# A change to a kernel

A Trainium2 kernel in Tile for eight cores. Each change is traced through the code before it is run; then its result is given, and at the end why.

## The inputs

From the reference program:

~~~python
kernel_name = 'mk_vit_tower_cls_d1_tok_img512_r4_086c2f'
~~~

The reference program's inputs, by name, type and shape, before any split over the cores:

~~~text
x: bfloat16 [64, 2, 104, 104]
cls_tok: bfloat16 [1, 1, 128]
L0_tok_gamma: bfloat16 [10, 104, 104]
L0_tok_beta: bfloat16 [10, 104, 104]
L0_tok_W: bfloat16 [128, 10, 8, 8]
L0_tok_b: bfloat16 [128]
L0_attn_Wq: bfloat16 [128, 128]
L0_attn_Wk: bfloat16 [128, 128]
L0_attn_Wv: bfloat16 [128, 128]
L0_attn_memory0: bfloat16 [128, 128]
L0_ffn_W: bfloat16 [7, 160, 160]
L0_ffn_b: bfloat16 [7, 160]
~~~

## The kernel

This version passes the check below.

~~~python
from concourse import mybir
import concourse.bass as bass
import concourse.tile as tile
import numpy as np
import ml_dtypes
from concourse.replica_groups import logical_to_physical_core_id, CoreAddress, get_dma_mask_from_physical
BF = mybir.dt.bfloat16
F32 = mybir.dt.float32
AL = mybir.AluOpType
AF = mybir.ActivationFunctionType
G = [list(range(8))]
AX = mybir.AxisListType.X
CH = [(0, 4), (4, 7), (7, 11), (11, 13)]
HALF = [(0, 7), (7, 13)]
PIECES = [(0, 7), (7, 13)]
GO = [0, 3, 4, 1, 2]
NPIX = 10.0 * 104 * 104
def input_shard_spec():
    return {}
def _consts():
    bf = ml_dtypes.bfloat16
    ca = np.zeros((128, 288), dtype=bf)
    for p in range(128):
        ca[p, p] = 1
    for s in range(2):
        for b in range(64):
            ca[64 * s + b, 128 + 2 * b + s] = 1
    for g in range(5):
        for c in range(2):
            for s in range(2):
                ca[g * 4 + c * 2 + s, 256 + c * 10 + g * 2 + s] = 1
    cb = np.zeros((128, 976), dtype=bf)
    for q in range(4):
        for k in range(2):
            for s in range(2):
                cb[q * 4 + k * 2 + s, (2 * q + s) * 64:(2 * q + s) * 64 + 64] = 1
    for p in range(128):
        cb[p, 512 + p % 64] = 1
        cb[p, 512 + 64 + p % 64] = 1
    cen = np.eye(128) - 1.0 / 128
    cb[:, 640:768] = cen.astype(bf)
    for b in range(64):
        cb[b, 768 + b] = 1
    cb[:, 832] = 1.0 / 128
    for q in range(4):
        for s in range(2):
            cb[:, 836 + q * 4 + s] = -1
            cb[:, 852 + q * 4 + 2 + s] = 1
    for q in range(16):
        for sx in range(2):
            cb[0, 896 + q * 4 + 2 + sx] = 1
    for c in range(2):
        for i in range(8):
            for j in range(8):
                px = c * 64 + i * 8 + j
                h = 0 if i < 4 else 1
                cb[px, 960 + h] = 1
                if j < 4:
                    cb[px, 960 + 4 + 2 + h] = 1
                else:
                    cb[px, 960 + 8 + 2 + h] = 1
    ct = np.zeros((8, 128, 144), dtype=bf)
    gm = np.ones((8, 128, 5, 13, 2), dtype=bf)
    for r in range(8):
        sr = min(2 * r, 11)
        for s in range(2):
            row = sr + s
            ok = (r <= 5) or (r == 6 and s == 1)
            for half in range(2):
                w = 1.0 if (row == 0 and half == 0) or (row == 12 and half == 1) else 2.0
                ct[r, 64 * s:64 * s + 64, half] = (1 + 2 * w) if ok else 0
                ct[r, 64 * s:64 * s + 64, 2 + half] = -w if ok else 0
            ct[r, 64 * s:64 * s + 64, 4] = 0.0 if ok else 1e30
            for c in range(2):
                for i in range(8):
                    for j in range(8):
                        px = c * 64 + i * 8 + j
                        for g in range(1, 5):
                            down = g >= 3
                            right = g in (2, 4)
                            if down and row == 0 and i < 4:
                                gm[r, px, g, :, s] = 0
                            if (not down) and row == 12 and i >= 4:
                                gm[r, px, g, :, s] = 0
                            if (not right) and j < 4:
                                gm[r, px, g, 0, s] = 0
                            if right and j >= 4:
                                gm[r, px, g, 12, s] = 0
    ct[:, :, 6:136] = gm.reshape(8, 128, 130)
    for r in range(8):
        ct[r, :, 136:136 + r] = 1
    return ca, cb, ct
def kernel(tc, ins, outs):
    nc = tc.nc
    out = outs[0]
    V, S, P, T = nc.vector, nc.scalar, nc.gpsimd, nc.tensor
    ET = mybir.EngineType
    ca_np, cb_np, ct_np = _consts()
    cad = nc.inline_tensor(ca_np, name="cad")
    cbd = nc.inline_tensor(cb_np, name="cbd")
    ctd = nc.inline_tensor(ct_np, name="ctd")
    with tc.sbuf_pool(name="sbuf", bufs=1) as pool, tc.psum_pool(name="pa", bufs=3) as ppa, tc.psum_pool(name="pb", bufs=3) as ppb, tc.psum_pool(name="pm", bufs=2) as pm:
        def sb(shape, dt, name):
            return pool.tile(shape, dt, name=name)
        def A(shape, dt, name):
            return ppa.tile(shape, dt, name=name, tag="a")
        def B(shape, dt, name):
            return ppb.tile(shape, dt, name=name, tag="b")
        def M(shape, dt, name):
            return pm.tile(shape, dt, name=name, tag="m")
        x = ins["x"][:, :, :, :].rearrange("b c i j -> b c (i j)")
        gb_in = [ins[n][:, :, :].rearrange("g i j -> g (i j)") for n in ("L0_tok_gamma", "L0_tok_beta")]
        xs = [sb([128, 8 + 1664 + 8], BF, f"xs{c}") for c in range(2)]
        xm = [t[:, 8:8 + 1664] for t in xs]
        wz = sb([128, 512], BF, "wz")
        gmr = [sb([20, 832], BF, f"gmr{k}") for k in range(2)]
        ca = sb([128, 288], BF, "ca")
        cb = sb([128, 976], BF, "cb")
        ct = sb([128, 144], BF, "ct")
        mi = sb([128, 7, 128], BF, "mi")
        W = sb([128, 640], BF, "W")
        W3 = sb([128, 4, 128], BF, "W3")
        brow = sb([1, 128], BF, "brow")
        ccol = sb([128, 1], BF, "ccol")
        crow = sb([64, 128], BF, "crow")
        wsq = sb([1, 2], F32, "wsq")
        sta = sb([128, 8, 2], F32, "sta")
        Sall = sb([128, 8, 128], BF, "Sall")
        oa = sb([128, 8, 13, 128], BF, "oa")
        o = sb([128, 13, 128], BF, "o")
        GX = {ET.PE, ET.Activation, ET.DVE, ET.Pool, ET.SP}
        def img(c, off, n):
            v = x[:, c, 0:n]
            return bass.AP(v.tensor, v.offset + off, [list(v.ap[0]), [1, n]])
        ncol = len(PIECES)
        with tc.collective(replica_groups=G, shared_outs=[sta[:], Sall[:], oa[:]], sems=2 + 2 * ncol) as cc, tc.manual_schedule(engines=GX):
            sems = cc.sems
            V.memset(xs[0][0:64, 0:424], 0.0)
            V.memset(xs[0][64:128, 0:8], 0.0)
            V.memset(xs[1][64:128, 1256:1680], 0.0)
            V.memset(xs[1][0:64, 1672:1680], 0.0)
            V.memset(xs[1][:, 0:8], 0.0)
            V.memset(xs[0][:, 1672:1680], 0.0)
            V.memset(wz[:], 0.0)
            for arm in tc.SwitchCoreId([ET.SP, ET.Activation], n=128):
                r = arm.logical % 8
                r0 = min(2 * r, 11) * 832
                D = nc.sync.dma_start
                D(out=xm[0][64:128], in_=img(0, r0 + 416, 1664))
                S.dma_start(out=gmr[0][:], in_=gb_in[0][:, r0:r0 + 1664].rearrange("g (s f) -> g s f", s=2))
                if r == 0:
                    D(out=xm[0][0:64, 416:1664], in_=img(0, r0, 1248))
                else:
                    D(out=xm[0][0:64], in_=img(0, r0 - 416, 1664))
                D(out=xm[1][0:64], in_=img(1, r0 - 416, 1664))
                n1 = 1248 if r >= 6 else 1664
                D(out=xm[1][64:128, 0:n1], in_=img(1, r0 + 416, n1))
                D(out=ct[:], in_=ctd[r])
                D(out=W[:], in_=ins["L0_tok_W"][:, :, :, :].rearrange("e c i j -> e (c i j)"))
                D(out=gmr[1][:], in_=gb_in[1][:, r0:r0 + 1664].rearrange("g (s f) -> g s f", s=2))
            P.dma_start(out=ca[:], in_=cad[:])
            nc.sync.dma_start(out=cb[:], in_=cbd[:])
            for i, n in enumerate(["L0_attn_Wq", "L0_attn_Wk", "L0_attn_Wv", "L0_attn_memory0"]):
                nc.sync.dma_start(out=W3[:, (0, 1, 3, 2)[i]], in_=ins[n][:, :])
            P.dma_start(out=crow[:], in_=ins["cls_tok"][0, :, :].broadcast_to([64, 128]))
            gt = sb([128, 5, 16, 2, 2], BF, "gt")
            V.memset(wsq[:], 1.0)
            eps7 = sb([128, 1], F32, "eps7")
            V.memset(eps7[:], 1e-7)
            V.memset(gt[:], 0.0)
            dum = M([128, 512], F32, "dum")
            def warm(n):
                for k in range(n):
                    T.matmul(dum[:], wz[:, 0:128], wz[:], start=True, stop=True)
            warm(7)
            S.activation(wsq[:, 1:2], wsq[:, 0:1], AF.Sqrt)
            ident = ca[:, 0:128]
            perm = ca[:, 128:256]
            selc = [ca[0:20, 256:266], ca[0:20, 266:276]]
            mk = cb[0:16, 0:512].rearrange("p (q b) -> p q b", b=64)
            cen = cb[:, 640:768]
            d64 = cb[:, 768:832]
            o128 = cb[:, 832:833]
            selk = [cb[:, 836:852], cb[:, 852:868]]
            krow = cb[0:1, 896:960]
            wcol = cb[:, 960:972].rearrange("p (k f) -> p k f", k=3)
            pf = sb([128, 8], F32, "pf")
            cf = sb([128, 128], F32, "cf")
            xp = sb([128, 13, 128], BF, "xp")
            xq = [sb([128, 14, 128], BF, f"xq{a}") for a in range(2)]
            def relay(eng, dst, w0, w1, row0, col0, c):
                n = w1 - w0
                base = 8 + row0 * 104 + col0 + 8 * w0
                src = xs[c][:, base:base + 7 * 104 + 8 * n]
                src = bass.AP(src.tensor, src.offset, [list(src.ap[0]), [8, n], [104, 8], [1, 8]])
                d = dst[:, w0:w1, 64 * c:64 * c + 64].rearrange("p w (i j) -> p w i j", i=8)
                (S.copy if eng is S else eng.tensor_copy)(d, src)
            gmx = [sb([20, 13, 64], BF, f"gmx{k}") for k in range(2)]
            def grelay(eng, k):
                eng.tensor_copy(gmx[k][:].rearrange("p w (i j) -> p w i j", j=8), gmr[k][:].rearrange("p (i w j) -> p w i j", i=8, w=13))
            gps = []
            def gtrans(k):
                g = M([128, 13, 10], F32, f"gps{k}")
                for j in range(13):
                    for c in range(2):
                        T.matmul(g[64 * c:64 * c + 64, j], gmx[k][:, j], selc[c], start=True, stop=True)
                gps.append(g)
            gtm = sb([128, 5, 13, 2], BF, "gtm")
            def gview(k):
                return gps[k][:].rearrange("p j (g s) -> p g j s", s=2)
            st = sb([128, 2, 6], F32, "st")
            sqx = sb([128, 2, 128], BF, "sqx")
            (a0, b0), (a1, b1) = HALF
            grelay(P, 0)
            gtrans(0)
            warm(4)
            cls = sb([128, 64], BF, "cls")
            cst = sb([64, 8], F32, "cst")
            cj = sb([64, 128], F32, "cj")
            accs = sb([128, 2, 4], F32, "accs")
            junk = sb([128, 416], BF, "junk")
            for c in range(2):
                relay(V, xp, a0, b0, 4, 0, c)
                relay(V, xq[0], a0, b0 + 1, 0, -4, c)
                relay(V, xq[1], a0, b0 + 1, 8, -4, c)
                if c == 0:
                    relay(V, xp, a1, b1, 4, 0, c)
                    relay(P, xq[0], a1 + 1, b1 + 1, 0, -4, c)
                    relay(P, xq[1], a1 + 1, b1 + 1, 8, -4, c)
                    P.dma_start(out=brow[:], in_=ins["L0_tok_b"][:].unsqueeze(0))
                else:
                    relay(P, xp, a1, b1, 4, 0, c)
                    relay(P, xq[0], a1 + 1, b1 + 1, 0, -4, c)
                    relay(P, xq[1], a1 + 1, b1 + 1, 8, -4, c)
                for h in range(2):
                    v = xs[c][:, 8 + 416 + 416 * h:8 + 832 + 416 * h]
                    S.activation(junk[:], v, AF.Copy, accum_out=accs[:, 0, 2 * c + h:2 * c + h + 1])
                    S.activation(junk[:], v, AF.Square, accum_out=accs[:, 1, 2 * c + h:2 * c + h + 1])
                if c == 0:
                    S.copy(gt[:, :, 0:13, 0, :], gview(0))
            V.tensor_tensor(gtm[:], gview(0), ct[:, 6:136].rearrange("p (g j s) -> p g j s", g=5, s=2), AL.mult)
            S.activation(sqx[:, 0:2], xp[:, 0:13:12], AF.Square)
            grelay(P, 1)
            P.dma_start(out=ccol[:], in_=ins["cls_tok"][0, :, :].rearrange("o e -> e o"), allow_slow_non_contiguous=True)
            gx = sb([128, 5, 13, 64, 2], BF, "gx")
            def trans(h, al, which, d):
                a, b = HALF[h]
                n = b - a
                if which == 0:
                    d[0] = al([128, n, 64, 2], BF, f"pe{h}")
                    for k in range(n):
                        T.matmul(d[0][:, k], xp[:, a + k], perm, is_transpose=True)
                else:
                    q = which - 1
                    d[which] = al([128, n + 1, 64, 2], BF, f"p{q}{h}")
                    for k in range(n + 1):
                        T.matmul(d[which][:, k], xq[q][:, a + k], perm, is_transpose=True)
            def srcs(h, d):
                n = HALF[h][1] - HALF[h][0]
                return [d[0][:, 0:n], d[2][:, 0:n], d[2][:, 1:n + 1], d[1][:, 0:n], d[1][:, 1:n + 1]]
            def gam(h, srcs, g):
                a, b = HALF[h]
                V.tensor_tensor(gx[:, g, a:b], srcs[g], gtm[:, g, a:b].unsqueeze(2).broadcast_to([128, b - a, 64, 2]), AL.mult)
            SS = sb([128, 2, 2, 128], BF, "SS")
            cv = [None] * 4
            def conv(c, al, gs):
                a, b = CH[c]
                if cv[c] is None:
                    cv[c] = al([128, b - a, 128], F32, f"cv{c}")
                for g in gs:
                    T.matmul(cv[c][:].rearrange("p j t -> p (j t)"), WT[:, g], gx[:, g, a:b].rearrange("p j b s -> p j s b"), start=(g == GO[0]), stop=False)
            d0, d1 = {}, {}
            WT = sb([128, 5, 128], BF, "WT")
            WX = sb([128, 2, 128], BF, "WX")
            MP = sb([128, 2, 128], BF, "MP")
            McT, P0cT = MP[:, 0], MP[:, 1]
            WvT = sb([128, 128], BF, "WvT")
            Y = sb([128, 2, 128], BF, "Y")
            Y2 = sb([128, 128], BF, "Y2")
            GT = sb([128, 64], BF, "GT")
            GB = sb([16, 4, 128], BF, "GB")
            vcl = sb([1, 128], BF, "vcl")
            ucl = sb([128, 64], BF, "ucl")
            scl = sb([128, 128], BF, "scl")
            ocl = sb([64, 128], BF, "ocl")
            h2c = sb([64, 128], F32, "h2c")
            ch = sb([64, 4], F32, "ch")
            cjk = sb([64, 128], F32, "cjk")
            tot = sb([128, 2], F32, "tot")
            ms = sb([128, 10], F32, "ms")
            dg = sb([128, 2, 64], BF, "dg")
            srow = sb([16, 64], BF, "srow")
            St = sb([16, 8, 64], BF, "St")
            for q in range(3):
                trans(0, A, q, d0)
            s0 = srcs(0, d0)
            wps = M([128, 5, 128], BF, "wps")
            for g in range(5):
                T.matmul(wps[:, g], W[:, 128 * g:128 * g + 128], ident, is_transpose=True)
            for q in range(3):
                trans(1, B, q, d1)
            s1 = srcs(1, d1)
            gtrans(1)
            tx = M([128, 2, 2, 128], F32, "tx")
            for q in range(2):
                T.matmul(tx[:, 0, q], xp[:, 12 * q], ident, start=True, stop=True)
            for q in range(2):
                T.matmul(tx[:, 1, q], sqx[:, q], ident, start=True, stop=True)
            S.copy(WT[:], wps[:])
            S.copy(gt[:, :, 0:13, 1, :], gview(1))
            S.copy(SS[:], tx[:])
            tps = M([128, 2, 128], BF, "tps")
            T.matmul(tps[:, 0], W3[:, 2], ident, is_transpose=True)
            T.matmul(tps[:, 1], W3[:, 3], ident, is_transpose=True)
            S.copy(WX[:], tps[:])
            sf = M([128, 2, 4], F32, "sf")
            for k in range(2):
                for q in range(2):
                    T.matmul(sf[:, k], SS[:, k, q], wcol[:, q + 1], start=(q == 0), stop=(q == 1))
            for g in GO:
                gam(0, s0, g)
            V.tensor_copy(pf[:], ct[:, 0:8])
            V.tensor_tensor(st[:, :, 0:4].rearrange("p k (c h) -> p k c h", c=2), accs[:].rearrange("p k (c h) -> p k c h", c=2), pf[:, 0:2].unsqueeze(1).unsqueeze(1).broadcast_to([128, 2, 2, 2]), AL.mult)
            V.tensor_tensor(st[:, :, 4:6], sf[:, :, 2:4], pf[:, 2:4].unsqueeze(1).broadcast_to([128, 2, 2]), AL.mult)
            sp = sb([128, 2], F32, "sp")
            V.tensor_reduce(sp[:], st[:], AX, AL.add)
            cc.remote_dma_broadcast_einops(sta[:], sp[:], remote_sem=sems[0], repeat="R p f -> S p R f")
            gam(1, s1, GO[0])
            gam(1, s1, GO[1])
            S.activation(cj[:], crow[:], AF.Copy, scale=1.0 / 128, accum_out=cst[:, 2:3])
            S.activation(cj[:], crow[:], AF.Square, accum_out=cst[:, 1:2])
            P.tensor_scalar(cf[:], cb[:, 512:640], 1.0 / NPIX, None, AL.mult)
            P.tensor_tensor(cst[:, 4:5], cst[:, 2:3], cst[:, 2:3], AL.mult)
            P.tensor_scalar(cst[:, 3:4], cst[:, 1:2], 1.0 / 128, 1e-5, AL.mult, AL.add)
            P.tensor_tensor(cst[:, 5:6], cst[:, 3:4], cst[:, 4:5], AL.subtract)
            P.tensor_copy(cls[:], ccol[:].broadcast_to([128, 64]))
            P.tensor_tensor(mi[:], ident.unsqueeze(1).broadcast_to([128, 7, 128]), ct[:, 136:143].unsqueeze(2).broadcast_to([128, 7, 128]), AL.mult)
            GTp = M([128, 64], F32, "GTp")
            for g in range(5):
                T.matmul(GTp[:], WT[:, g], gt[:, g].rearrange("p j k s -> p (j k s)"), start=(g == 0), stop=False)
            T.matmul(GTp[:], brow[:], krow, start=False, stop=True)
            S.copy(GT[:], GTp[:])
            conv(0, A, GO)
            mps = M([128, 2, 128], F32, "mps")
            T.matmul(mps[:, 0], W3[:, 0], W3[:, 1], start=True, stop=True)
            T.matmul(mps[:, 1], W3[:, 0], WX[:, 0], start=True, stop=True)
            S.copy(Y[:], mps[:])
            GBp = M([16, 4, 128], BF, "GBp")
            for c, (a, b) in enumerate(CH):
                T.matmul(GBp[:, c], GT[:, 4 * a:4 * a + 16], ident, is_transpose=True)
            S.copy(GB[:], GBp[:])
            conv(1, A, GO)
            mp2 = M([128, 3, 128], F32, "mp2")
            T.matmul(mp2[:, 0], Y[:, 0], cen, start=True, stop=True)
            T.matmul(mp2[:, 1], cen, Y[:, 1], start=True, stop=True)
            T.matmul(mp2[:, 2], cen, WX[:, 1], start=True, stop=True)
            S.copy(Y2[:], mp2[:, 0])
            S.copy(P0cT, mp2[:, 1])
            S.activation(WvT[:], mp2[:, 2], AF.Copy, scale=0.01)
            cc.wait_inc(sems[0], 16, acquire=[sta[:]])
            gam(1, s1, GO[2])
            V.tensor_reduce(tot[:], sta[:].rearrange("p r k -> p k r"), AX, AL.add)
            sps = M([128, 512], F32, "sps")
            T.matmul(sps[:, 0:2], cf[:], tot[:], start=True, stop=True)
            S.activation(ms[:, 8:9], sps[:, 0:1], AF.Square)
            S.activation(ms[:, 2:3], sps[:, 1:2], AF.Identity, bias=eps7[:])
            S.copy(ms[:, 0:1], sps[:, 0:1])
            S.activation(ms[:, 1:2], ms[:, 8:9], AF.Sqrt, bias=ms[:, 2:3], scale=-1.0)
            conv(2, A, GO[0:2])
            conv(3, B, GO[0:2])
            gam(1, s1, GO[3])
            V.tensor_scalar(dg[:, 0], d64, ms[:, 0:1], None, AL.mult)
            V.tensor_scalar(dg[:, 1], d64, ms[:, 1:2], None, AL.mult)
            mp3 = M([128, 128], F32, "mp3")
            T.matmul(mp3[:], Y2[:], cen, start=True, stop=True)
            S.copy(McT, mp3[:])
            for k in range(2):
                T.matmul(sps[0:16, 64:128], selk[k], dg[:, k], start=(k == 0), stop=(k == 1))
            S.copy(srow[:], sps[0:16, 64:128])
            conv(2, A, GO[2:4])
            conv(3, B, GO[2:4])
            gam(1, s1, GO[4])
            V.tensor_tensor(St[:], mk, srow[:].unsqueeze(1).broadcast_to([16, 8, 64]), AL.mult)
            V.tensor_tensor(ms[:, 3:4], ms[:, 1:2], ms[:, 1:2], AL.mult)
            V.reciprocal(cst[:, 5:6], cst[:, 5:6])
            V.scalar_tensor_tensor(ms[:, 5:6], ms[:, 3:4], 1e-5, pf[:, 4:5], AL.mult, AL.add)
            V.reciprocal(ms[:, 7:8], ms[:, 3:4])
            epc = ms[:, 5:6]
            P.tensor_scalar(cst[:, 6:7], cst[:, 5:6], 64.0, None, AL.mult)
            conv(2, A, GO[4:5])
            conv(3, B, GO[4:5])
            T.matmul(sps[0:1, 128:256], ccol[:], WvT[:], start=True, stop=True)
            T.matmul(sps[:, 256:320], McT, cls[:], start=True, stop=True)
            hX = sb([128, 13, 128], BF, "hX")
            Ux = sb([128, 13, 128], BF, "Ux")
            sq = sb([128, 13, 128], BF, "sq")
            ht = sb([128, 13, 128], BF, "ht")
            hz = sb([128, 13, 128], BF, "hz")
            vv = sb([128, 13, 128], BF, "vv")
            t1 = sb([128, 13], F32, "t1")
            t2 = sb([128, 13], F32, "t2")
            e2 = sb([128, 13], F32, "e2")
            vs = sb([128, 13], F32, "vs")
            rsd = sb([128, 13], F32, "rsd")
            zd = sb([128, 13], F32, "zd")
            Fb = sb([128, 3, 2, 128], BF, "Fb")
            St_b = sb([128, 128], BF, "St_b")
            T0b = sb([128, 128], BF, "T0b")
            def corr(c):
                n = CH[c][1] - CH[c][0]
                T.matmul(cv[c][:].rearrange("p j t -> p (j t)"), GB[:, c], St[:, 0:2 * n], start=False, stop=True)
            corr(0)
            corr(1)
            corr(2)
            corr(3)
            stp = B([128, 2, 13], F32, "stp")
            vp = [None] * 4
            tp = [None] * 2
            def tok(c):
                a, b = CH[c]
                for j in range(a, b):
                    T.matmul(tp[c // 2][:, j - CH[c // 2 * 2][0]], hX[:, j], ident, is_transpose=True)
                for j in range(a, b):
                    T.matmul(vp[c][:, j - a], hX[:, j], WvT[:], start=True, stop=True)
            def stats(c):
                a, b = CH[c]
                for j in range(a, b):
                    T.matmul(stp[:, 0, j:j + 1], hX[:, j], o128, start=True, stop=True)
                for j in range(a, b):
                    T.matmul(stp[:, 1, j:j + 1], sq[:, j], o128, start=True, stop=True)
            def chain(a, b):
                V.tensor_copy(t1[:, a:b], stp[:, 0, a:b])
                V.tensor_tensor(t1[:, a:b], t1[:, a:b], t1[:, a:b], AL.mult)
                V.scalar_tensor_tensor(t2[:, a:b], stp[:, 1, a:b], epc, t1[:, a:b], AL.add, AL.subtract)
                V.reciprocal(vs[:, a:b], t2[:, a:b])
            def vsc(c):
                a, b = CH[c]
                V.tensor_tensor(vv[:, a:b], vp[c][:], vs[:, a:b].unsqueeze(2).broadcast_to([128, b - a, 128]), AL.mult)
            def hte(eng, c):
                a, b = CH[c]
                q0 = CH[c // 2 * 2][0]
                (S.copy if eng is S else V.tensor_copy)(ht[:, a:b], tp[c // 2][:, a - q0:b - q0])
            def facc(c):
                a, b = CH[c]
                for j in range(a, b):
                    for s in range(2):
                        T.matmul(Fp[s][:], ht[64 * s:64 * s + 64, j], vv[64 * s:64 * s + 64, j], start=(j == 0), stop=(j == b - 1), skip_group_check=True)
            def uproj(c, al):
                a, b = CH[c]
                up = al([128, b - a, 128], F32, f"up{c}")
                T.matmul(up[:].rearrange("p j t -> p (j t)"), McT, hX[:, a:b].rearrange("p j t -> p (j t)"), start=True, stop=True)
                return up
            def hxe(eng, c):
                a, b = CH[c]
                (S.copy if eng is S else V.tensor_copy)(hX[:, a:b], cv[c][:])
            def sqe(eng, c):
                a, b = CH[c]
                if eng is S:
                    S.activation(sq[:, a:b], cv[c][:], AF.Square)
                else:
                    eng.tensor_tensor(sq[:, a:b], hX[:, a:b], hX[:, a:b], AL.mult)
            hxe(S, 0)
            hxe(V, 2)
            sqe(S, 0)
            tp[0] = A([128, 7, 128], BF, "tpA")
            vp[0] = A([128, 4, 128], F32, "vp0")
            hxe(S, 1)
            sqe(S, 1)
            tok(0)
            stats(0)
            hxe(V, 3)
            sqe(V, 2)
            sqe(V, 3)
            vp[1] = A([128, 3, 128], F32, "vp1")
            tok(1)
            stats(1)
            hte(S, 0)
            hte(S, 1)
            chain(0, 7)
            tp[1] = B([128, 6, 128], BF, "tpB")
            vp[2] = B([128, 4, 128], F32, "vp2")
            tok(2)
            stats(2)
            vsc(0)
            hte(S, 2)
            S.activation(vcl[:], sps[0:1, 128:256], AF.Copy, scale=cst[0:1, 6:7])
            S.copy(ucl[:], sps[:, 256:320])
            S.activation(cst[:, 7:8], cst[:, 5:6], AF.Sqrt)
            T.matmul(sps[:, 384:512], crow[0:1], vcl[:], start=True, stop=True)
            S.copy(scl[:], sps[:, 384:512])
            Fp = [M([128, 128], F32, f"Fp{s}") for s in range(2)]
            vp[3] = A([128, 2, 128], F32, "vp3")
            tok(3)
            stats(3)
            facc(0)
            vsc(1)
            chain(7, 13)
            hte(S, 3)
            S.copy(Fb[:, 0, 0], Fp[0][:])
            S.copy(Fb[:, 0, 1], Fp[1][:])
            facc(1)
            vsc(2)
            S.copy(Fb[:, 1, 0], Fp[0][:])
            S.copy(Fb[:, 1, 1], Fp[1][:])
            up0 = uproj(0, A)
            up1 = uproj(1, A)
            vsc(3)
            facc(2)
            S.copy(Fb[:, 2, 0], Fp[0][:])
            S.copy(Fb[:, 2, 1], Fp[1][:])
            facc(3)
            S.copy(T0b[:], Fp[0][:])
            V.tensor_tensor(St_b[:], Fp[1][:], T0b[:], AL.add)
            cc.remote_dma_broadcast_einops(Sall[:], St_b[:], remote_sem=sems[1], repeat="R p f -> S p R f")
            S.copy(Ux[:, 0:4], up0[:])
            V.tensor_copy(Ux[:, 4:7], up1[:])
            up2 = uproj(2, B)
            up3 = uproj(3, B)
            S.copy(Ux[:, 7:11], up2[:])
            V.tensor_copy(Ux[:, 11:13], up3[:])
            S.activation(rsd[:], vs[:], AF.Sqrt)
            S.activation(zd[:], t2[:], AF.Sqrt, scale=ms[:, 7:8])
            for j in range(9, 13):
                P.tensor_scalar(hz[:, j], ht[:, j], zd[:, j:j + 1], None, AL.mult)
            V.tensor_tensor(hz[:, 0:9], ht[:, 0:9], zd[:, 0:9].unsqueeze(2).broadcast_to([128, 9, 128]), AL.mult)
            pos = [None] * 4
            offm = {}
            scal = [A, A, A]
            def scores(c, grp, eng):
                a, b = CH[c]
                n = b - a
                ncols = sum(n - jj for jj in grp) * 64
                scp = A([128, ncols], F32, f"scp{c}_{grp[0]}")
                scs = sb([128, ncols], BF, f"scs{c}_{grp[0]}")
                off = 0
                for jj in grp:
                    w = (n - jj) * 64
                    for s in range(2):
                        T.matmul(scp[64 * s:64 * s + 64, off:off + w], hX[:, a + jj, 64 * s:64 * s + 64], Ux[:, a + jj:b, 64 * s:64 * s + 64], start=True, stop=True)
                    for q in range(jj, n):
                        offm[(c, jj, q)] = (scs, off + 64 * (q - jj))
                    off += w
                (S.copy if eng is S else V.tensor_copy)(scs[:], scp[:])
            def base_(c, al):
                a, b = CH[c]
                n = b - a
                po = al([128, n, 128], F32, f"po{c}")
                pos[c] = po
                for j in range(n):
                    T.matmul(po[:, j], hX[:, a + j], P0cT, start=(j == 0), stop=False)
            def fbase(c):
                a, b = CH[c]
                for j in range(b - a):
                    for s in range(2):
                        T.matmul(pos[c][64 * s:64 * s + 64, j], Ux[:, a + j, 64 * s:64 * s + 64], Fb[:, c - 1, s], start=False, stop=False)
            def apply_(c):
                a, b = CH[c]
                for j in range(b - a):
                    for jj in range(j + 1):
                        scs, off = offm[(c, jj, j)]
                        for s in range(2):
                            T.matmul(pos[c][64 * s:64 * s + 64, j], scs[64 * s:64 * s + 64, off:off + 64], vv[64 * s:64 * s + 64, a + jj], start=False, stop=False)
            def resid(c):
                a, b = CH[c]
                T.matmul(pos[c][:].rearrange("p j t -> p (j t)"), ident, hz[:, a:b].rearrange("p j t -> p (j t)"), start=False, stop=False)
            scores(0, [0, 1], S)
            scores(0, [2, 3], V)
            scores(1, [0, 1, 2], S)
            base_(0, B)
            base_(1, B)
            base_(2, B)
            fbase(1)
            fbase(2)
            scores(2, [0, 1], V)
            scores(2, [2, 3], S)
            scores(3, [0, 1], V)
            apply_(0)
            apply_(1)
            pxp = M([128, 128], F32, "pxp")
            T.matmul(pxp[:], ident, scl[:], start=True, stop=False)
            cc.wait_inc(sems[1], 16, acquire=[Sall[:]])
            for k in range(7):
                T.matmul(pxp[:], mi[:, k], Sall[:, k], start=False, stop=(k == 6))
            Pb = sb([128, 2, 128], BF, "Pb")
            S.copy(Pb[:, 0], pxp[:])
            V.tensor_tensor(Pb[:, 1], pxp[:], T0b[:], AL.add)
            V.tensor_scalar(e2[:], t2[:], 1.28e-3, None, AL.mult)
            bn = sb([128, 13, 6], F32, "bn")
            f = sb([128, 8, 13], F32, "f")
            def pfin(c):
                a, b = CH[c]
                for j in range(b - a):
                    for s in range(2):
                        T.matmul(pos[c][64 * s:64 * s + 64, j], Ux[:, a + j, 64 * s:64 * s + 64], Pb[:, s], start=False, stop=(j == b - a - 1))
            def bstat(c):
                a, b = CH[c]
                for j in range(b - a):
                    V.bn_stats(bn[:, a + j], pos[c][:, j])
            sm = sb([128, 13, 2], F32, "sm")
            def small(a, b):
                q = slice(a, b)
                V.tensor_tensor(sm[:, q], bn[:, q, 1:3], bn[:, q, 4:6], AL.add)
                V.tensor_tensor(f[:, 1, q], bn[:, q, 1], bn[:, q, 4], AL.subtract)
                V.tensor_tensor(f[:, 3, q], sm[:, q, 1], e2[:, q], AL.add)
                V.scalar_tensor_tensor(f[:, 1, q], f[:, 1, q], 32.0, f[:, 1, q], AL.mult, AL.mult)
                V.tensor_tensor(f[:, 3, q], f[:, 3, q], f[:, 1, q], AL.add)
                V.reciprocal(f[:, 3, q], f[:, 3, q])
                S.activation(f[:, 4, q], f[:, 3, q], AF.Sqrt, scale=128.0)
            def small2(a, b):
                q = slice(a, b)
                V.scalar_tensor_tensor(f[:, 5, q], sm[:, q, 0], -0.5, f[:, 4, q], AL.mult, AL.mult)
                V.tensor_tensor(f[:, 4, q], f[:, 4, q], rsd[:, q], AL.add)
            def fin(c, engs):
                a, b = CH[c]
                for j in range(b - a):
                    A_, B_ = f[:, 4, a + j:a + j + 1], f[:, 5, a + j:a + j + 1]
                    if engs[j] is S:
                        S.activation(o[:, a + j], pos[c][:, j], AF.Identity, bias=B_, scale=A_)
                    else:
                        V.tensor_scalar(o[:, a + j], pos[c][:, j], A_, B_, AL.mult, AL.add)
            resid(0)
            pfin(0)
            resid(1)
            pfin(1)
            bstat(0)
            small(0, 4)
            bstat(1)
            small2(0, 4)
            fin(0, [S, S, S, V])
            small(4, 7)
            base_(3, A)
            fbase(3)
            apply_(2)
            apply_(3)
            resid(2)
            pfin(2)
            resid(3)
            pfin(3)
            bstat(2)
            small2(4, 7)
            fin(1, [S, S, V])
            bstat(3)
            small(7, 13)
            small2(7, 13)
            fin(2, [S, V, S, V])
            fin(3, [S, V])
            cp2 = M([64, 128], F32, "cp2")
            T.matmul(cp2[:], cls[:], P0cT, start=True, stop=False)
            T.matmul(cp2[:], ucl[:], scl[:], start=False, stop=True)
            V.scalar_tensor_tensor(h2c[:], cp2[:], cst[:, 7:8], crow[:], AL.mult, AL.add, accum_out=ch[:, 0:1])
            S.activation(cjk[:], h2c[:], AF.Square, accum_out=ch[:, 1:2])
            V.tensor_scalar(ch[:, 0:2], ch[:, 0:2], 1.0 / 128, None, AL.mult)
            V.tensor_tensor(ch[:, 2:3], ch[:, 0:1], ch[:, 0:1], AL.mult)
            V.scalar_tensor_tensor(ch[:, 1:2], ch[:, 1:2], 1e-5, ch[:, 2:3], AL.add, AL.subtract)
            V.reciprocal(ch[:, 1:2], ch[:, 1:2])
            S.activation(ch[:, 2:3], ch[:, 1:2], AF.Sqrt)
            V.scalar_tensor_tensor(ch[:, 3:4], ch[:, 0:1], -1.0, ch[:, 2:3], AL.mult, AL.mult)
            V.tensor_scalar(ch[:, 2:3], ch[:, 2:3], 1.0, None, AL.add)
            V.tensor_scalar(ocl[:], h2c[:], ch[:, 2:3], ch[:, 3:4], AL.mult, AL.add)
            outv = out[:, :, :]
            for arm in tc.SwitchCoreId([ET.Pool, ET.SP], n=128):
                me = arm.logical % 8
                base = arm.logical - me
                tgt = logical_to_physical_core_id(base, 0)
                if me == 0:
                    cc.wait_entry_barrier(synchronizes=[oa[:]])
                    def store(eng, src, r, a, b):
                        if r == 6:
                            eng.dma_start(out=outv[:, 157 + a:157 + b, :], in_=src[64:128, a:b])
                            return
                        t0 = 1 + 26 * r
                        dst = outv[:, t0:t0 + 26, :].rearrange("b (s t) e -> s b t e", s=2)[:, :, a:b, :].rearrange("s b t e -> s b (t e)")
                        eng.dma_start(out=dst, in_=src[:, a:b].rearrange("p t e -> p (t e)"))
                    for k, (a, b) in enumerate(PIECES):
                        store(nc.sync, o, 0, a, b)
                        for far in range(2):
                            rs = [1, 2, 3] if not far else [4, 5, 6]
                            tot_inc = 0
                            for r in rs:
                                m = get_dma_mask_from_physical(logical_to_physical_core_id(base + r, 0), tgt)
                                tot_inc += bin(m).count("1")
                            cc.wait_inc(sems[2 + 2 * k + far], tot_inc, acquire=[oa[:, rs[0]:rs[-1] + 1, a:b]])
                            for r in rs:
                                store(nc.sync if r % 2 else P, oa[:, r], r, a, b)
                    nc.sync.dma_start(out=outv[:, 0, :], in_=ocl[:])
                elif me <= 6:
                    far = 1 if me >= 4 else 0
                    myp = logical_to_physical_core_id(arm.logical, 0)
                    pa = CoreAddress.from_physical(tgt)
                    mask = get_dma_mask_from_physical(myp, tgt)
                    for k, (a, b) in enumerate(PIECES):
                        cc.remote_dma(oa[:, me, a:b], o[:, a:b], remote_sem=sems[2 + 2 * k + far], pid=pa.pnc, routing_id=pa.rid, dma_engine_mask=mask)
~~~

## The check

Each version is built for the chip and then run in the instruction-level simulator with its race detector on. The run must end, and the outputs must be finite and agree with the reference within bounds. A version can fail by a data race, a semaphore race, a deadlock, NaN or inf, wrong values, a read of memory that it has not written, or a refusal by the build. The simulator fills memory that was never written with NaN and refuses most reads of bytes that still belong to an earlier tile. Tile gives a tile its slot at its first write; tiles of one tag take their slots in the order in which the code first writes them, while other ready work may be reordered; a deadlock over slots is found when the kernel is built.

## Change 1, to the kernel above

~~~diff
--- before.py
+++ after.py
@@ -200,14 +200,15 @@
                 eng.tensor_copy(gmx[k][:].rearrange("p w (i j) -> p w i j", j=8), gmr[k][:].rearrange("p (i w j) -> p w i j", i=8, w=13))
             gps = []
             def gtrans(k):
-                g = M([128, 13, 10], F32, f"gps{k}")
+                gf = M([128, 160], F32, f"gps{k}")
+                g = gf[:, 0:130].rearrange("p (j k) -> p j k", k=10)
                 for j in range(13):
                     for c in range(2):
                         T.matmul(g[64 * c:64 * c + 64, j], gmx[k][:, j], selc[c], start=True, stop=True)
-                gps.append(g)
+                gps.append((g, gf))
             gtm = sb([128, 5, 13, 2], BF, "gtm")
             def gview(k):
-                return gps[k][:].rearrange("p j (g s) -> p g j s", s=2)
+                return gps[k][0].rearrange("p j (g s) -> p g j s", s=2)
             st = sb([128, 2, 6], F32, "st")
             sqx = sb([128, 2, 128], BF, "sqx")
             (a0, b0), (a1, b1) = HALF
@@ -219,6 +220,7 @@
             cj = sb([64, 128], F32, "cj")
             accs = sb([128, 2, 4], F32, "accs")
             junk = sb([128, 416], BF, "junk")
+            junkv = sb([128, 416], BF, "junkv")
             for c in range(2):
                 relay(V, xp, a0, b0, 4, 0, c)
                 relay(V, xq[0], a0, b0 + 1, 0, -4, c)
@@ -232,14 +234,17 @@
                     relay(P, xp, a1, b1, 4, 0, c)
                     relay(P, xq[0], a1 + 1, b1 + 1, 0, -4, c)
                     relay(P, xq[1], a1 + 1, b1 + 1, 8, -4, c)
+                if c == 1:
+                    S.activation(sqx[:, 0:2], xp[:, 0:13:12], AF.Square)
                 for h in range(2):
                     v = xs[c][:, 8 + 416 + 416 * h:8 + 832 + 416 * h]
-                    S.activation(junk[:], v, AF.Copy, accum_out=accs[:, 0, 2 * c + h:2 * c + h + 1])
-                    S.activation(junk[:], v, AF.Square, accum_out=accs[:, 1, 2 * c + h:2 * c + h + 1])
+                    i = 2 * c + h
+                    if c == 0:
+                        V.tensor_scalar(junkv[:], v, 1.0, 0.0, AL.mult, AL.add, accum_out=accs[:, 0, i:i + 1])
+                    S.activation(junk[:], v, AF.Square, accum_out=accs[:, 1, i:i + 1])
                 if c == 0:
                     S.copy(gt[:, :, 0:13, 0, :], gview(0))
             V.tensor_tensor(gtm[:], gview(0), ct[:, 6:136].rearrange("p (g j s) -> p g j s", g=5, s=2), AL.mult)
-            S.activation(sqx[:, 0:2], xp[:, 0:13:12], AF.Square)
             grelay(P, 1)
             P.dma_start(out=ccol[:], in_=ins["cls_tok"][0, :, :].rearrange("o e -> e o"), allow_slow_non_contiguous=True)
             gx = sb([128, 5, 13, 64, 2], BF, "gx")
@@ -297,26 +302,30 @@
             wps = M([128, 5, 128], BF, "wps")
             for g in range(5):
                 T.matmul(wps[:, g], W[:, 128 * g:128 * g + 128], ident, is_transpose=True)
-            for q in range(3):
-                trans(1, B, q, d1)
-            s1 = srcs(1, d1)
-            gtrans(1)
             tx = M([128, 2, 2, 128], F32, "tx")
             for q in range(2):
                 T.matmul(tx[:, 0, q], xp[:, 12 * q], ident, start=True, stop=True)
             for q in range(2):
                 T.matmul(tx[:, 1, q], sqx[:, q], ident, start=True, stop=True)
+            for q in range(3):
+                trans(1, B, q, d1)
+            s1 = srcs(1, d1)
+            gtrans(1)
+            sf = gps[1][1][:, 130:138].rearrange("p (k f) -> p k f", k=2)
             S.copy(WT[:], wps[:])
+            S.copy(SS[:], tx[:])
+            for h in range(2):
+                v = xs[1][:, 8 + 416 + 416 * h:8 + 832 + 416 * h]
+                S.activation(junk[:], v, AF.Copy, accum_out=accs[:, 0, 2 + h:3 + h])
             S.copy(gt[:, :, 0:13, 1, :], gview(1))
-            S.copy(SS[:], tx[:])
             tps = M([128, 2, 128], BF, "tps")
             T.matmul(tps[:, 0], W3[:, 2], ident, is_transpose=True)
             T.matmul(tps[:, 1], W3[:, 3], ident, is_transpose=True)
             S.copy(WX[:], tps[:])
-            sf = M([128, 2, 4], F32, "sf")
             for k in range(2):
                 for q in range(2):
                     T.matmul(sf[:, k], SS[:, k, q], wcol[:, q + 1], start=(q == 0), stop=(q == 1))
+            conv(0, A, GO[0:3])
             for g in GO:
                 gam(0, s0, g)
             V.tensor_copy(pf[:], ct[:, 0:8])
@@ -327,12 +336,7 @@
             cc.remote_dma_broadcast_einops(sta[:], sp[:], remote_sem=sems[0], repeat="R p f -> S p R f")
             gam(1, s1, GO[0])
             gam(1, s1, GO[1])
-            S.activation(cj[:], crow[:], AF.Copy, scale=1.0 / 128, accum_out=cst[:, 2:3])
-            S.activation(cj[:], crow[:], AF.Square, accum_out=cst[:, 1:2])
             P.tensor_scalar(cf[:], cb[:, 512:640], 1.0 / NPIX, None, AL.mult)
-            P.tensor_tensor(cst[:, 4:5], cst[:, 2:3], cst[:, 2:3], AL.mult)
-            P.tensor_scalar(cst[:, 3:4], cst[:, 1:2], 1.0 / 128, 1e-5, AL.mult, AL.add)
-            P.tensor_tensor(cst[:, 5:6], cst[:, 3:4], cst[:, 4:5], AL.subtract)
             P.tensor_copy(cls[:], ccol[:].broadcast_to([128, 64]))
             P.tensor_tensor(mi[:], ident.unsqueeze(1).broadcast_to([128, 7, 128]), ct[:, 136:143].unsqueeze(2).broadcast_to([128, 7, 128]), AL.mult)
             GTp = M([128, 64], F32, "GTp")
@@ -340,7 +344,7 @@
                 T.matmul(GTp[:], WT[:, g], gt[:, g].rearrange("p j k s -> p (j k s)"), start=(g == 0), stop=False)
             T.matmul(GTp[:], brow[:], krow, start=False, stop=True)
             S.copy(GT[:], GTp[:])
-            conv(0, A, GO)
+            conv(0, A, GO[3:5])
             mps = M([128, 2, 128], F32, "mps")
             T.matmul(mps[:, 0], W3[:, 0], W3[:, 1], start=True, stop=True)
             T.matmul(mps[:, 1], W3[:, 0], WX[:, 0], start=True, stop=True)
@@ -349,6 +353,11 @@
             for c, (a, b) in enumerate(CH):
                 T.matmul(GBp[:, c], GT[:, 4 * a:4 * a + 16], ident, is_transpose=True)
             S.copy(GB[:], GBp[:])
+            S.activation(cj[:], crow[:], AF.Copy, scale=1.0 / 128, accum_out=cst[:, 2:3])
+            S.activation(cj[:], crow[:], AF.Square, accum_out=cst[:, 1:2])
+            P.tensor_tensor(cst[:, 4:5], cst[:, 2:3], cst[:, 2:3], AL.mult)
+            P.tensor_scalar(cst[:, 3:4], cst[:, 1:2], 1.0 / 128, 1e-5, AL.mult, AL.add)
+            P.tensor_tensor(cst[:, 5:6], cst[:, 3:4], cst[:, 4:5], AL.subtract)
             conv(1, A, GO)
             mp2 = M([128, 3, 128], F32, "mp2")
             T.matmul(mp2[:, 0], Y[:, 0], cen, start=True, stop=True)
@@ -359,6 +368,7 @@
             S.activation(WvT[:], mp2[:, 2], AF.Copy, scale=0.01)
             cc.wait_inc(sems[0], 16, acquire=[sta[:]])
             gam(1, s1, GO[2])
+            gam(1, s1, GO[3])
             V.tensor_reduce(tot[:], sta[:].rearrange("p r k -> p k r"), AX, AL.add)
             sps = M([128, 512], F32, "sps")
             T.matmul(sps[:, 0:2], cf[:], tot[:], start=True, stop=True)
@@ -368,7 +378,7 @@
             S.activation(ms[:, 1:2], ms[:, 8:9], AF.Sqrt, bias=ms[:, 2:3], scale=-1.0)
             conv(2, A, GO[0:2])
             conv(3, B, GO[0:2])
-            gam(1, s1, GO[3])
+            gam(1, s1, GO[4])
             V.tensor_scalar(dg[:, 0], d64, ms[:, 0:1], None, AL.mult)
             V.tensor_scalar(dg[:, 1], d64, ms[:, 1:2], None, AL.mult)
             mp3 = M([128, 128], F32, "mp3")
@@ -379,7 +389,6 @@
             S.copy(srow[:], sps[0:16, 64:128])
             conv(2, A, GO[2:4])
             conv(3, B, GO[2:4])
-            gam(1, s1, GO[4])
             V.tensor_tensor(St[:], mk, srow[:].unsqueeze(1).broadcast_to([16, 8, 64]), AL.mult)
             V.tensor_tensor(ms[:, 3:4], ms[:, 1:2], ms[:, 1:2], AL.mult)
             V.reciprocal(cst[:, 5:6], cst[:, 5:6])
@@ -413,7 +422,8 @@
             corr(1)
             corr(2)
             corr(3)
-            stp = B([128, 2, 13], F32, "stp")
+            stb = B([128, 512], F32, "stb")
+            stp = stb[:, 0:26].rearrange("p (k j) -> p k j", k=2)
             vp = [None] * 4
             tp = [None] * 2
             def tok(c):
@@ -429,8 +439,7 @@
                 for j in range(a, b):
                     T.matmul(stp[:, 1, j:j + 1], sq[:, j], o128, start=True, stop=True)
             def chain(a, b):
-                V.tensor_copy(t1[:, a:b], stp[:, 0, a:b])
-                V.tensor_tensor(t1[:, a:b], t1[:, a:b], t1[:, a:b], AL.mult)
+                S.activation(t1[:, a:b], stp[:, 0, a:b], AF.Square)
                 V.scalar_tensor_tensor(t2[:, a:b], stp[:, 1, a:b], epc, t1[:, a:b], AL.add, AL.subtract)
                 V.reciprocal(vs[:, a:b], t2[:, a:b])
             def vsc(c):
@@ -445,6 +454,10 @@
                 for j in range(a, b):
                     for s in range(2):
                         T.matmul(Fp[s][:], ht[64 * s:64 * s + 64, j], vv[64 * s:64 * s + 64, j], start=(j == 0), stop=(j == b - 1), skip_group_check=True)
+            def tacc(c):
+                a, b = CH[c]
+                for j in range(a, b):
+                    T.matmul(Tp[:], ht[:, j], vv[:, j], start=(j == 0), stop=(j == 12))
             def uproj(c, al):
                 a, b = CH[c]
                 up = al([128, b - a, 128], F32, f"up{c}")
@@ -459,81 +472,72 @@
                     S.activation(sq[:, a:b], cv[c][:], AF.Square)
                 else:
                     eng.tensor_tensor(sq[:, a:b], hX[:, a:b], hX[:, a:b], AL.mult)
-            hxe(S, 0)
-            hxe(V, 2)
-            sqe(S, 0)
+            for c in range(4):
+                if c == 3:
+                    pass
+                hxe(S, c)
+            for c in range(3):
+                sqe(V, c)
+            sqe(P, 3)
             tp[0] = A([128, 7, 128], BF, "tpA")
             vp[0] = A([128, 4, 128], F32, "vp0")
-            hxe(S, 1)
-            sqe(S, 1)
             tok(0)
             stats(0)
-            hxe(V, 3)
-            sqe(V, 2)
-            sqe(V, 3)
             vp[1] = A([128, 3, 128], F32, "vp1")
             tok(1)
             stats(1)
+            chain(0, 7)
             hte(S, 0)
             hte(S, 1)
-            chain(0, 7)
             tp[1] = B([128, 6, 128], BF, "tpB")
             vp[2] = B([128, 4, 128], F32, "vp2")
             tok(2)
+            vp[3] = stb[:, 256:512].rearrange("p (j e) -> p j e", j=2)
+            tok(3)
             stats(2)
+            stats(3)
             vsc(0)
+            chain(7, 13)
             hte(S, 2)
+            hte(S, 3)
+            Tp = M([128, 128], F32, "Tp")
+            tacc(0)
+            up0 = uproj(0, A)
+            vsc(1)
+            vsc(2)
+            tacc(1)
+            for j in (11, 12):
+                S.activation(vv[:, j], vp[3][:, j - 11], AF.Copy, scale=vs[:, j:j + 1])
+            tacc(2)
+            tacc(3)
+            S.copy(St_b[:], Tp[:])
+            cc.remote_dma_broadcast_einops(Sall[:], St_b[:], remote_sem=sems[1], repeat="R p f -> S p R f")
+            up1 = uproj(1, A)
+            up2 = uproj(2, A)
+            V.tensor_copy(Ux[:, 0:4], up0[:])
+            up3 = uproj(3, A)
+            S.activation(zd[:], t2[:], AF.Sqrt, scale=ms[:, 7:8])
+            S.copy(Ux[:, 4:7], up1[:])
+            V.tensor_copy(Ux[:, 7:11], up2[:])
+            S.copy(Ux[:, 11:13], up3[:])
+            for j in range(9, 13):
+                P.tensor_scalar(hz[:, j], ht[:, j], zd[:, j:j + 1], None, AL.mult)
             S.activation(vcl[:], sps[0:1, 128:256], AF.Copy, scale=cst[0:1, 6:7])
             S.copy(ucl[:], sps[:, 256:320])
-            S.activation(cst[:, 7:8], cst[:, 5:6], AF.Sqrt)
             T.matmul(sps[:, 384:512], crow[0:1], vcl[:], start=True, stop=True)
             S.copy(scl[:], sps[:, 384:512])
-            Fp = [M([128, 128], F32, f"Fp{s}") for s in range(2)]
-            vp[3] = A([128, 2, 128], F32, "vp3")
-            tok(3)
-            stats(3)
-            facc(0)
-            vsc(1)
-            chain(7, 13)
-            hte(S, 3)
-            S.copy(Fb[:, 0, 0], Fp[0][:])
-            S.copy(Fb[:, 0, 1], Fp[1][:])
-            facc(1)
-            vsc(2)
-            S.copy(Fb[:, 1, 0], Fp[0][:])
-            S.copy(Fb[:, 1, 1], Fp[1][:])
-            up0 = uproj(0, A)
-            up1 = uproj(1, A)
-            vsc(3)
-            facc(2)
-            S.copy(Fb[:, 2, 0], Fp[0][:])
-            S.copy(Fb[:, 2, 1], Fp[1][:])
-            facc(3)
-            S.copy(T0b[:], Fp[0][:])
-            V.tensor_tensor(St_b[:], Fp[1][:], T0b[:], AL.add)
-            cc.remote_dma_broadcast_einops(Sall[:], St_b[:], remote_sem=sems[1], repeat="R p f -> S p R f")
-            S.copy(Ux[:, 0:4], up0[:])
-            V.tensor_copy(Ux[:, 4:7], up1[:])
-            up2 = uproj(2, B)
-            up3 = uproj(3, B)
-            S.copy(Ux[:, 7:11], up2[:])
-            V.tensor_copy(Ux[:, 11:13], up3[:])
-            S.activation(rsd[:], vs[:], AF.Sqrt)
-            S.activation(zd[:], t2[:], AF.Sqrt, scale=ms[:, 7:8])
-            for j in range(9, 13):
-                P.tensor_scalar(hz[:, j], ht[:, j], zd[:, j:j + 1], None, AL.mult)
-            V.tensor_tensor(hz[:, 0:9], ht[:, 0:9], zd[:, 0:9].unsqueeze(2).broadcast_to([128, 9, 128]), AL.mult)
             pos = [None] * 4
             offm = {}
             scal = [A, A, A]
-            def scores(c, grp, eng):
-                a, b = CH[c]
-                n = b - a
-                ncols = sum(n - jj for jj in grp) * 64
-                scp = A([128, ncols], F32, f"scp{c}_{grp[0]}")
-                scs = sb([128, ncols], BF, f"scs{c}_{grp[0]}")
+            def scores(grps, eng):
+                ncols = sum((CH[c][1] - CH[c][0] - jj) * 64 for c, jj in grps)
+                nm = f"{grps[0][0]}_{grps[0][1]}"
+                scp = A([128, ncols], F32, f"scp{nm}")
+                scs = sb([128, ncols], BF, f"scs{nm}")
                 off = 0
-                for jj in grp:
+                for c, jj in grps:
+                    a, b = CH[c]
+                    n = b - a
                     w = (n - jj) * 64
                     for s in range(2):
                         T.matmul(scp[64 * s:64 * s + 64, off:off + w], hX[:, a + jj, 64 * s:64 * s + 64], Ux[:, a + jj:b, 64 * s:64 * s + 64], start=True, stop=True)
@@ -563,19 +567,33 @@
             def resid(c):
                 a, b = CH[c]
                 T.matmul(pos[c][:].rearrange("p j t -> p (j t)"), ident, hz[:, a:b].rearrange("p j t -> p (j t)"), start=False, stop=False)
-            scores(0, [0, 1], S)
-            scores(0, [2, 3], V)
-            scores(1, [0, 1, 2], S)
+            scores([(0, 0), (0, 1)], S)
+            scores([(0, 2), (0, 3)], V)
+            scores([(1, 0), (1, 1), (1, 2)], S)
+            Fp = [M([128, 128], F32, f"Fp{s}") for s in range(2)]
+            facc(0)
+            S.copy(Fb[:, 0, 0], Fp[0][:])
+            S.copy(Fb[:, 0, 1], Fp[1][:])
             base_(0, B)
+            facc(1)
+            V.tensor_copy(Fb[:, 1, 0], Fp[0][:])
+            V.tensor_copy(Fb[:, 1, 1], Fp[1][:])
+            for j in range(0, 9):
+                V.tensor_scalar(hz[:, j], ht[:, j], zd[:, j:j + 1], None, AL.mult)
             base_(1, B)
+            facc(2)
+            S.copy(Fb[:, 2, 0], Fp[0][:])
+            S.copy(Fb[:, 2, 1], Fp[1][:])
             base_(2, B)
+            facc(3)
+            S.copy(T0b[:], Fp[0][:])
+            apply_(0)
             fbase(1)
+            apply_(1)
+            scores([(2, 0), (2, 1)], V)
+            scores([(2, 2), (2, 3), (3, 0), (3, 1)], S)
+            S.activation(rsd[:], vs[:], AF.Sqrt)
             fbase(2)
-            scores(2, [0, 1], V)
-            scores(2, [2, 3], S)
-            scores(3, [0, 1], V)
-            apply_(0)
-            apply_(1)
             pxp = M([128, 128], F32, "pxp")
             T.matmul(pxp[:], ident, scl[:], start=True, stop=False)
             cc.wait_inc(sems[1], 16, acquire=[Sall[:]])
~~~

### Trace

1. The diff, in order.
 - `gtrans`: tile `gps{k}` becomes [128,160] F32 (640 B, one bank, tag "m"); `g` is its columns 0:130, and `gps` holds pairs.
 - `junkv` is new in SBUF. For c=0 the sum goes to V through `accum_out`; `sqx` moves ahead into the loop.
 - `tx` moves ahead of `trans(1, B, ...)` and `gtrans(1)`; `sf` becomes columns 130:138 of `gps1`; the c=1 sums move down on S.
 - `conv(0, A, GO[0:3])` is added before the `gam(0, s0, g)` loop; the later call becomes `conv(0, A, GO[3:5])`.
 - The `cst` preparation moves below `GB`; `gam(1, ...)` calls move up.
 - `stp` and `vp[3]` become views of one bank `stb` (tag "b"); `chain` uses S Square.
 - `hxe`/`sqe` are reordered, `sqe(P, 3)` is new; `tacc` into `Tp` (tag "m") replaces the sum of the two `Fp`; `uproj` goes all to A.
 - `S.activation(cst[:, 7:8], cst[:, 5:6], AF.Sqrt)` is removed.
 - `scores` takes (c, jj) pairs; `Fp`, `facc`, `fbase`, `apply_` and `rsd` are reordered.

2. The `gps` views. 13·10 = 130 columns, with `sf` at 130:138, end inside 160. `gview` uses `gps[k][0]`, already a view, so dropping `[:]` is consistent. The `sf` matmuls use `start=True`, which the Trainium skill's PSUM page says clears written bits over the bank and not data. The gtrans matmuls are each complete, so the cleared bits cost nothing. This closes.

3. `accs`. Row 0 columns 0 and 1 come from V (c=0), columns 2 and 3 from S at `accs[:, 0, 2 + h:3 + h]`; row 1 has all four from S. `st` reads them after all writers in code order. `junkv` is written by V alone. `sqx` in trip c=1 follows `relay(P, xp, a1, b1, 4, 0, c)`, so blocks 0 and 12 of `xp` for both c are written. This closes.

4. Tag "m", two slots, around the moved `tx`. `dum`, then `gps0`, hold the slots; `wps` takes the slot of `dum`, whose last access is `warm(4)`. `tx` needs `gps0` ended, by `S.copy(gt[:, :, 0:13, 0, :], gview(0))` and the `gtm` product, both earlier in code. `gps1` needs `wps` ended, by `S.copy(WT[:], wps[:])`, which stands just after `gtrans(1)` on S but depends only on the `wps` transposes. `tps` needs `tx` ended by `S.copy(SS[:], tx[:])`. No cycle up to here.

5. The early `conv(0, A, GO[0:3])`. `GO = [0, 3, 4, 1, 2]`, so g = 0, 3, 4. First trip: `cv[0] = al([128, b - a, 128], F32, ...)` is a full 2 KiB bank of tag "a", and the matmul reads `gx[:, 0, 0:4]`, with `WT[:, 0]` as weights. Who has written `gx[:, 0, 0:4]` by then? The writer of that region is `gam(0, s0, 0)`, through `V.tensor_tensor(gx[:, g, a:b], ...)` with a:b = 0:7. The unchanged loop `for g in GO: gam(0, s0, g)` stands after the new line. `gx` has no memset, and no earlier line writes it. Thus g=0, then g=3, then g=4 each read a region whose writer comes later in the code.

6. What ordering does that make? Dependencies follow the order in which the code traces accesses. The matmul is the earlier access, so there is no producer for it to wait on. `gam(0, s0, 0)` writes `gx[:, 0, 0:7]`, which overlaps 0:4, and so has to wait for that matmul to finish reading.

7. Can the matmul start? Tag "a" has `bufs=3`. Its tiles so far, from `trans(0, A, q, d0)` for q = 0, 1, 2, are `pe0`, `p00` and `p10`: all three slots. `cv0` is the fourth and gets its slot at its first write, the g=0 matmul. It needs one of the three ended.
 - `pe0` = d0[0] is read by `gam(0, s0, 0)`.
 - `p00` = d0[1] is read by `gam` for g = 3 and 4 (`srcs` entries 3, 4).
 - `p10` = d0[2] is read by `gam` for g = 1 and 2.
 Every one of these reads stands after the new line, so no slot is free when PE reaches it.

8. Could V still free a slot? The kernel runs under `tc.manual_schedule(engines=GX)`, GX containing DVE and PE, so V issues in written order. The first of the loop is g = 0. It waits on the g=0 matmul of step 6; that matmul waits for a slot of step 7. The gams for g = 1 and 2, which would free `p10` and have no conflict with the three early matmuls, stand behind g = 0, 3, 4 on V. The manual schedule keeps V in written order, so they cannot pass. Nothing before the loop on V ends an "a" tile. The cycle is matmul → slot → `gam(0, s0, 0)` → matmul, and it exists on every schedule.

9. In the earlier kernel the same `conv(0, A, GO)` stood after `GTp`, hence after the gams: both the data and the slots were ready there. The move of three taps is what reverses both relations.

10. `cst[:, 7:8]`. The only writer was the removed Sqrt. `V.scalar_tensor_tensor(h2c[:], cp2[:], cst[:, 7:8], crow[:], ...)` still reads it at the tail. No added line writes column 7: the others written are 1 to 6. That is a second fault, a read of unwritten SBUF, but it lies far behind the block of step 8.

11. Remaining places. `vp[3]` occupies fp32 columns 256:512 of `stb` and `stp` 0:26, disjoint; the matmuls there are single start/stop groups. `sqe(P, 3)` takes the non-S branch and reads SBUF `hX`, legal for GpSimd. `Tp` replaces the two partial sums: 128 contraction rows cover both s halves. `T0b` is still written from `Fp[0]` after `facc(3)`, before `Pb`. The `stats` of chunk 3 precede `chain(7, 13)`. These close.

12. Weighing. Three candidates remain: the wait cycle of step 8, the unwritten `gx` read of step 5, and the unwritten `cst` column of step 10. The `gx` read sits in the very instruction that cannot obtain its output slot, so the cycle comes before any data is read, unless the builder objects to the unwritten `gx` operand itself, which the printed lines do not show. The `cst` read is met last. The forecast is a slot deadlock found at build, with a read of unwritten memory as the nearest alternative.

Verdict before the run: it deadlocks (chance of passing: 2 in 100).

### Result

The version deadlocked.

~~~text
concourse.bass_interp.DeadlockException: Deadlock detected!
Tile cv0_1377 (needed by I-1378, InstMatmult from kernel.py::276) is waiting for a slot of tag 'a' of pool 'pa' (bufs=3); all of that tag's slots are held by p00_1285, p10_1294, pe0_1277.
If the tiles on a line above must be live at the same time, raise bufs= for their tag or give some of them another tag.
Core 0, ins I-1379, InstMatmult from kernel.py::276 deadlocked waiting for instruction I-1378, InstMatmult from kernel.py::276 to start in instruction I-1379
Core 0, ins I-1380, InstMatmult from kernel.py::276 deadlocked waiting for instruction I-1379, InstMatmult from kernel.py::276 to start in instruction I-1380
Core 0, ins I-1381, InstTensorTensor from kernel.py::268 deadlocked waiting for instruction I-1378, InstMatmult from kernel.py::276 to complete in instruction I-1381
Core 0, ins I-1382, InstTensorTensor from kernel.py::268 deadlocked waiting for instruction I-1379, InstMatmult from kernel.py::276 to complete in instruction I-1382
Core 0, ins I-1382, InstTensorTensor from kernel.py::268 deadlocked waiting for instruction I-1381, InstTensorTensor from kernel.py::268 to start in instruction I-1382
Core 0, ins I-1383, InstTensorTensor from kernel.py::268 deadlocked waiting for instruction I-1382, InstTensorTensor from kernel.py::268 to start in instruction I-1383
Core 0, ins I-1386, InstTensorCopy from kernel.py::331 deadlocke
~~~

## Trying a fix

Steps 5 to 8 found it: I-1378 is the first tap needing `cv0_1377`; `pe0_1277`, `p00_1285` and `p10_1294` hold tag 'a', and I-1381 is `gam(0, s0, 0)`. The three taps must follow the gam loop. Step 10's missing Sqrt writer is also restored.

~~~diff
--- before.py
+++ after.py
@@ -326,7 +326,7 @@
                 for q in range(2):
                     T.matmul(sf[:, k], SS[:, k, q], wcol[:, q + 1], start=(q == 0), stop=(q == 1))
-            conv(0, A, GO[0:3])
             for g in GO:
                 gam(0, s0, g)
+            conv(0, A, GO[0:3])
             V.tensor_copy(pf[:], ct[:, 0:8])
             V.tensor_tensor(st[:, :, 0:4].rearrange("p k (c h) -> p k c h", c=2), accs[:].rearrange("p k (c h) -> p k c h", c=2), pf[:, 0:2].unsqueeze(1).unsqueeze(1).broadcast_to([128, 2, 2, 2]), AL.mult)
@@ -594,4 +594,5 @@
             scores([(2, 2), (2, 3), (3, 0), (3, 1)], S)
             S.activation(rsd[:], vs[:], AF.Sqrt)
+            S.activation(cst[:, 7:8], cst[:, 5:6], AF.Sqrt)
             fbase(2)
             pxp = M([128, 128], F32, "pxp")
~~~

The five gams no longer wait on a tap, so they end `pe0`, `p00` and `p10` and write `gx` before `cv0` opens. The later two taps join the same open bank. Recounting tags "a", "b" and "m" through `po3` and `cp2` shows each slot's last reader earlier in code. `cst` column 7 is written before the tail reads it. The main remaining risk is a hidden fault in the new `accum_out` form or the `stb` views. Chance of passing: 85 in 100.

The patched version passed the check.

The run confirms that the kernel passes with both hunks in place; it was not run on a chip. Moving the three taps below the gam loop cures the fault, and they still stand before `GTp`, so the early split of `conv(0, ...)` is kept. Given up is only their place ahead of the five products, which could not work. The restored Sqrt hunk was not run alone, so its need rests on the code. The forecast's recount has one exception: the slot of `wps` goes to `gps1`, and its last reader, `S.copy(WT[:], wps[:])`, stands after `gtrans(1)` in code. That is safe, because the copy needs only the `wps` transposes and waits on nothing from `gtrans(1)`. `cv0` also needs only one of the three "a" slots, so it may open before the last of the five gams has run.

## Why change 1 failed

The deciding rule is that dependencies follow the written order, and that a slot is freed only when the accesses of its tile are done; it comes from the code and the message. The first tap waited for an "a" slot, and the first gam, which frees one, waited for that tap to read `gx`, with the other gams queued behind it. Before the change, `conv(0, A, GO)` stood after the gams, which had written `gx` and read the "a" tiles. A second rule, which this run did not reach, is that a column which is read needs a writer: the removed Sqrt had supplied `cst[:, 7:8]`.

On a chip. The build stops while the instructions are being ordered, so no program exists and nothing reaches a chip.

The trace in hindsight. The forecast was right. Steps 5, 7 and 8 decided it and hold: the unwritten `gx`, the three held slots, and the written order on the Vector engine.

Step 12 left open whether the builder would first object to the unwritten `gx`; the result settles that the slot deadlock came first. Step 10's second fault, the unwritten `cst[:, 7:8]`, is real in the code, but its failure was never run by itself. The patched version restores `S.activation(cst[:, 7:8], cst[:, 5:6], AF.Sqrt)` together with the move, and passes.

To carry over. When a consumer is moved earlier under a manual schedule, check that every producer of its operands is still written before it, and that the readers which free its output tag's slots do not stand after it while also waiting on it, directly or behind another instruction in their engine's queue. When a line is removed, look for later readers of what it wrote.
